# A change to a kernel

A Trainium2 kernel in Tile for eight cores. Each change is traced through the code before it is run; then its result is given, and at the end why.

## The inputs

From the reference program:

~~~python
kernel_name = 'mk_xattn_ffn_d1_seqx_r4_6b7252'
~~~

The reference program's inputs, by name, type and shape, before any split over the cores:

~~~text
x: bfloat16 [2, 512, 1024]
ctx_4096: bfloat16 [2, 1024, 1024]
L0_xattn_x1_scale: bfloat16 [1]
L0_xattn_x1_zp: bfloat16 [1]
L0_xattn_x2_scale: bfloat16 [1]
L0_xattn_x2_zp: bfloat16 [1]
L0_ffn_gate_w: bfloat16 [8, 1024]
L0_ffn_base_w: bfloat16 [1024, 1024]
L0_ffn_base_b: bfloat16 [1024]
L0_ffn_lora_A: bfloat16 [8, 16, 1024]
L0_ffn_lora_B: bfloat16 [8, 1024, 16]
~~~

## The kernel

This version passes the check below.

~~~python
from concourse import bass, mybir
from concourse.libnrt import PhysicalAddress, get_dma_mask_from_physical, logical_to_physical_core_id
from concourse.masks import make_identity
F32 = mybir.dt.float32
BF16 = mybir.dt.bfloat16
F16 = mybir.dt.float16
ALU = mybir.AluOpType
AF = mybir.ActivationFunctionType
ET = mybir.EngineType
P = 128
D = 1024
E = 8
R = 16
EPS = 1e-5
OFF = 1024.0
HALF = 512
Q = 256
AG = R + 1
QR = 32
CQ = (1, 0, 2, 3)
def input_shard_spec():
    return {
        "x": ("core_a", ("core_b", "hbm"), None),
        "ctx_4096": ("core_a", None, None),
        "L0_ffn_lora_B": (None, ("core_a", "core_b", "hbm"), None),
        "L0_ffn_lora_A": (("core_a", "core_b", "hbm"), None, None),
        "L0_ffn_gate_w": (("core_a", "core_b", "hbm"), None),
    }
def _phys(logical, arm):
    return logical_to_physical_core_id(logical % 128, arm.node_id_4, trn_type="TRN2")
def kernel(tc, ins, outs):
    nc = tc.nc
    out = outs[0][:, :, :].flatten_outer_dims()
    x = ins["x"][:, :, :].flatten_outer_dims()
    ctx = ins["ctx_4096"][:, :, :].flatten_outer_dims()
    W = ins["L0_ffn_base_w"][:, :]
    Bv = ins["L0_ffn_base_b"]
    A = ins["L0_ffn_lora_A"][:, :, :]
    LB, G = ins["L0_ffn_lora_B"][:, :, :], ins["L0_ffn_gate_w"][:, :]
    sc = [ins[f"L0_xattn_{n}"] for n in ("x1_scale", "x2_scale", "x2_zp", "x1_zp")]
    v, s, g, pe, sy = nc.vector, nc.scalar, nc.gpsimd, nc.tensor, nc.sync
    with (
        tc.sbuf_pool(name="const", bufs=1) as cp,
        tc.sbuf_pool(name="work", bufs=1) as wp,
        tc.psum_pool(name="pst", bufs=3) as pst,
        tc.psum_pool(name="psm", bufs=1) as psm,
    ):
        def col(nm, n=1, dt=F32):
            return cp.tile([P, n], dt, name=nm)
        eva = wp.tile([P, 8, 9, AG + 1], BF16, name="eva")
        ev = [wp.tile([P, 8, 8, QR], BF16, name=f"ev{q}") for q in range(4)]
        BT = wp.tile([P, 8, 1, P], BF16, name="BT")
        res = [wp.tile([P, 8, Q], BF16, name=f"res{q}") for q in range(4)]
        mine = [wp.tile([P, Q], BF16, name=f"mine{q}") for q in range(4)]
        srow = cp.tile([1, 4], BF16, name="srow")
        idh = cp.tile([P, P], F16, name="idh")
        W2 = 2 * QR
        wa = wp.tile([W2 + AG, D], BF16, name="wa")
        def load_scal(eng, i):
            eng.dma_start(srow[:, i : i + 1], sc[i][:].rearrange("(a b) -> a b", b=1))
        with tc.manual_schedule():
            for i in (0, 3):
                load_scal(g, i)
            g.dma_start(wa[W2 + R :, :], G)
            zt = cp.tile([P, HALF], BF16, name="zt")
            v.memset(zt[:], 0.0)
            bvt = wp.tile([P, D], BF16, name="bvt")
            v.memset(bvt[:], 0.0)
            g.dma_start(bvt[0:1], Bv[:].rearrange("(a b) -> a b", a=1))
            make_identity(nc, idh[:])
        with (
            tc.manual_schedule(),
            tc.collective(
                replica_groups=[list(range(8))],
                shared_outs=[t[:] for t in [eva, BT] + ev + res],
                sems=14,
            ) as cc,
        ):
            nhalf = col("nhalf")
            v.memset(nhalf[:], -0.5)
            R2 = cp.tile([P, P], BF16, name="R2")
            v.memset(R2[:], 0.0)
            ws = wp.tile([P, D], BF16, name="ws")
            v.memset(ws[2 * QR :], 0.0)
            onesm = cp.tile([P, P], BF16, name="onesm")
            v.memset(onesm[:], 1.0)
            sha = wp.tile([P, 9, QR + AG + 1], BF16, name="sha")
            v.memset(sha[:, :, QR + AG :], 0.0)
            xt = wp.tile([P, D], BF16, name="xt")
            cv = ctx.rearrange("(h p j) n -> p h j n", h=2, j=4)
            ct = [wp.tile([P, 2, D], BF16, name=f"ct{c}") for c in range(4)]
            lbt = wp.tile([P, E, R], BF16, name="lbt")
            def load_ctx(lo, hi):
                c, n = lo // 2048, hi - lo
                sy.dma_start(
                    ct[c][:].rearrange("p j n -> p (j n)")[:, lo % 2048 : lo % 2048 + n],
                    cv[:, c // 2].rearrange("p j n -> p (j n)")[:, lo % 4096 : lo % 4096 + n],
                )
            Wv = W.rearrange("(q r i) d -> q r i d", q=4, i=QR)
            def load_w(eng, dst, pair):
                pid = eng.partition_id()
                eng.dma_start(dst, Wv[pair : pair + 2, bass.ds(pid, 1)].rearrange("q r i d -> q (r i) d"))
            for h in range(2):
                sy.dma_start(xt[:, h * HALF : (h + 1) * HALF], x[:, h * HALF : (h + 1) * HALF])
            load_ctx(0, 1408)
            load_scal(sy, 1)
            load_scal(sy, 2)
            load_ctx(1408, 2048)
            load_ctx(2 * D, 3 * D)
            sy.dma_start(wa[W2 : W2 + R, :], A.rearrange("e r d -> (e r) d"))
            for j in range(3, 8):
                load_ctx(j * D, (j + 1) * D)
            warm = col("warm")
            s.activation(warm[:], zt[:, 0:1], AF.Sigmoid)
            onesc = col("onesc", 1, F16)
            v.memset(onesc[:], 1.0)
            onesr = cp.tile([1, P], BF16, name="onesr")
            v.memset(onesr[:], 1.0)
            wmean = cp.tile([P, 8, QR], BF16, name="wmean")
            v.memset(wmean[:], 0.0)
            v.memset(wa[0:1, 0:Q], 0.0)
            load_w(s, wa[0:W2], 0)
            sy.dma_start(lbt[:], LB.rearrange("e p r -> p e r"))
            load_w(sy, ws[0:W2], 2)
            idb = cp.tile([P, P], BF16, name="idb")
            dummy = psm.tile([P, HALF], F32, name="o1")
            def keep_warm(n):
                for _ in range(n):
                    pe.matmul(dummy[:], zt[:, 0:P], zt[:], start=True, stop=True)
            smt = psm.tile([P, HALF], F32, name="sm")
            scal = psm.tile([P, 8], F32, name="o0")
            keep_warm(7)
            pe.matmul(scal[:, 0:3], onesr[:], srow[:, 0:3], start=True, stop=True)
            st1 = cp.tile([P, 2, 6], F32, name="st1")
            for h in range(2):
                v.bn_stats(st1[:, h, :], xt[:, h * HALF : (h + 1) * HALF])
            mv1 = col("mv1", 2)
            v.bn_aggr(mv1[:], st1[:])
            rs = col("rs", 2)
            zo = col("zo", 2)
            sv = col("sv")
            rs1, z1o, rs2, z2o = rs[:, 0:1], zo[:, 0:1], rs[:, 1:2], zo[:, 1:2]
            rstd1 = col("rstd1")
            ve1 = col("ve1")
            nm1 = col("nm1")
            v.tensor_scalar(ve1[:], mv1[:, 1:2], EPS, None, op0=ALU.add)
            g.tensor_tensor(rstd1[:], ve1[:], nhalf[:], op=ALU.pow)
            v.reciprocal(rs[:], scal[:, 0:2])
            v.tensor_scalar(z2o, scal[:, 2:3], OFF, None, op0=ALU.add)
            v.tensor_copy(sv[:], scal[:, 0:1])
            keep_warm(1)
            v.tensor_scalar(nm1[:], mv1[:, 0:1], -1.0, None, op0=ALU.mult)
            rcs, cs0, hif, ff, cs = (col(nm) for nm in ("rcs", "cs0", "hif", "ff", "cs"))
            hib = col("hib", 1, BF16)
            L = cp.tile([P, P], BF16, name="L")
            v.tensor_mul(rcs[:], rs1, rs2)
            v.tensor_mul(cs0[:], sv[:], scal[:, 1:2])
            pe.matmul(smt[:, 0:1], onesr[:], srow[:, 3:4], start=True, stop=True)
            keep_warm(1)
            v.tensor_copy(hib[:], rcs[:])
            nz1 = col("nz1")
            q2 = [wp.tile([P, 2, D], F16, name=f"q2_{c}") for c in range(4)]
            def p1(eng, b, lo=0, hi=D):
                o_, i_ = q2[b // 2][:, b % 2, lo:hi], ct[b // 2][:, b % 2, lo:hi]
                if eng is s:
                    s.activation(o_, i_, AF.Identity, scale=rs2, bias=z2o)
                else:
                    eng.tensor_scalar(o_, i_, rs2, z2o, op0=ALU.mult, op1=ALU.add)
            y = [psm.tile([P, HALF], F32, name=f"y{h}") for h in range(2)]
            q1 = wp.tile([P, D], F16, name="q1")
            q1T = wp.tile([P, 2, 4, P], F16, name="q1T")
            def p2(b, lo=0, hi=D):
                o_ = q2[b // 2][:, b % 2, lo:hi]
                v.tensor_scalar(o_, o_, OFF, OFF + 255.0, op0=ALU.max, op1=ALU.min)
            def mm1(b, hs=(0, 1)):
                for h in hs:
                    pe.matmul(
                        y[h][:],
                        q1T[:, b // 4, b % 4, :],
                        q2[b // 2][:, b % 2, h * HALF : (h + 1) * HALF],
                        start=False,
                        stop=b == 7,
                    )
            a1 = col("a1")
            v.tensor_mul(a1[:], rstd1[:], rs1)
            v.tensor_scalar(z1o, smt[:, 0:1], OFF, None, op0=ALU.add)
            v.tensor_copy(hif[:], hib[:])
            nb1 = col("nb1")
            v.tensor_scalar(nb1[:], nm1[:], a1[:], z1o, op0=ALU.mult, op1=ALU.add)
            v.tensor_copy(idb[:], idh[:])
            p1(s, 0)
            p1(g, 1)
            shw = wp.tile([P, 3, 8, QR], BF16, name="shw")
            tpa = pst.tile([P, 8, W2 + AG + 1], BF16, name="tp")
            for k in range(8):
                pe.transpose(tpa[:, k, 0 : W2 + AG], wa[:, k * P : (k + 1) * P], idb[0 : W2 + AG, 0 : W2 + AG])
            lg = smt[:, P : P + E * R].rearrange("p (e r) -> p e r", r=R)
            rsum = scal[:, 4:5]
            wsum = smt[:, 272 : 272 + QR + AG]
            tpq = [pst.tile([P, 4, P], F16, name="tp") for _ in range(2)]
            def quant(eng, h):
                sl = slice(h * HALF, (h + 1) * HALF)
                eng.tensor_scalar(q1[:, sl], xt[:, sl], a1[:], nb1[:], op0=ALU.mult, op1=ALU.add)
            def clamp(h):
                sl = slice(h * HALF, (h + 1) * HALF)
                v.tensor_scalar(q1[:, sl], q1[:, sl], OFF, OFF + 255.0, op0=ALU.max, op1=ALU.min)
                for j in range(4):
                    pe.transpose(tpq[h][:, j, :], q1[:, bass.ds(h * HALF + j, P, step=4)], idh[:])
            quant(v, 0)
            v.tensor_mul(ff[:], cs0[:], hif[:])
            quant(g, 1)
            clamp(0)
            v.tensor_scalar(L[:], idb[:], hif[:], None, op0=ALU.mult)
            for h in range(2):
                sl = slice(h * HALF, (h + 1) * HALF)
                pe.matmul(y[h][:], L[:], xt[:, sl], start=True, stop=False)
            p1(g, 3)
            p1(s, 2, 0, HALF)
            s.copy(sha[:, 0:8, 0 : QR + AG], tpa[:, :, QR : W2 + AG])
            p1(s, 2, HALF, D)
            p2(0)
            def put_q1T(lo, hi):
                v.tensor_scalar(q1T[:, 0, lo:hi], tpq[0][:, lo:hi], z1o, ff[:], op0=ALU.subtract, op1=ALU.mult)
            v.scalar_tensor_tensor(nz1[:], z1o, -1.0, ff[:], op0=ALU.mult, op1=ALU.mult)
            put_q1T(0, 2)
            for k in range(8):
                pe.matmul(wsum, onesm[:], sha[:, k, 0 : QR + AG], start=k == 0, stop=k == 7)
            mm1(0)
            clamp(1)
            p2(1)
            mm1(1)
            p1(s, 4, 0, HALF + Q)
            put_q1T(2, 4)
            p2(2)
            def add_rsum(lo, hi):
                for k in range(lo, hi):
                    pe.matmul(rsum, q1T[:, k // 4, k % 4, :], onesc[:], start=k == 0, stop=k == 7)
            add_rsum(0, 4)
            mm1(2)
            wdiag = cp.tile([QR, QR], F32, name="wdiag")
            wcol = cp.tile([QR, 1], F32, name="wcol")
            v.scalar_tensor_tensor(
                wdiag[:], wsum[0:QR, 0:QR], 1.0, idb[0:QR, 0:QR], op0=ALU.mult, op1=ALU.mult, accum_out=wcol[:]
            )
            p2(3)
            mm1(3)
            s.activation(q1T[:, 1], tpq[1][:], AF.Identity, scale=ff[:], bias=nz1[:])
            s.copy(sha[:, 8, QR : QR + AG], wsum[:, QR:])
            v.tensor_copy(sha[0:QR, 8, QR + AG :], wcol[:])
            p1(g, 4, HALF + Q, D)
            def send(i, dst, src):
                return cc.remote_dma_broadcast_einops(
                    dst, src, remote_sem=cc.sems[i], repeat="R p k q -> S p R k q", local_sem=cc.sems[3]
                )
            p1(g, 5, HALF, D)
            p1(g, 6, HALF, D)
            inc = send(0, eva[:], sha[:, :, QR:])
            p1(g, 7, HALF + Q, D)
            p2(4)
            mm1(4)
            p1(v, 5, 0, HALF)
            add_rsum(4, 8)
            p1(s, 6, 0, HALF)
            for h in (1, 0):
                p2(5, h * HALF, (h + 1) * HALF)
                mm1(5, (h,))
            v.reciprocal(cs[:], hif[:])
            p1(v, 7, 0, HALF)
            p1(s, 7, HALF, HALF + Q)
            s.copy(shw[:, 0], tpa[:, :, 0:QR])
            ecs = col("ecs")
            s.activation(R2[0:1], onesr[:], AF.Identity, scale=hif[0:1])
            s.activation(ecs[:], hif[:], AF.Square, scale=EPS**0.5)
            for h in range(2):
                p2(6, h * HALF, (h + 1) * HALF)
                mm1(6, (h,))
            sbt = cp.tile([P, 1, P], BF16, name="sbt")
            tpt = pst.tile([P, P], BF16, name="tp")
            tpw = psm.tile([P, 2, 8, QR], BF16, name="o1")
            def turn_w():
                for c in range(2):
                    for k in range(8):
                        rows = slice(c * QR, (c + 1) * QR)
                        pe.transpose(tpw[:, c, k], ws[:, k * P : (k + 1) * P], idb[:, rows])
            mrx = col("mrx")
            v.tensor_mul(mrx[:], mv1[:, 0:1], hif[:])
            nz2o = col("nz2o")
            v.tensor_scalar(nz2o[:], z2o, -1.0, None, op0=ALU.mult)
            for h in range(2):
                p2(7, h * HALF, (h + 1) * HALF)
                mm1(7, (h,))
            ctr = col("ctr")
            v.tensor_scalar(ctr[:], rsum, nz2o[:], mrx[:], op0=ALU.mult, op1=ALU.subtract)
            pe.transpose(tpt[:], lbt[:].rearrange("p e r -> p (e r)"), idb[:])
            turn_w()
            inc += send(0, ev[0][:], sha[:, 0:8, 0:QR])
            cc.wait_inc(cc.sems[0], inc, acquire=[eva[:], ev[0][:]])
            inc = send(1, ev[1][:], shw[:, 0])
            xr = wp.tile([P, D], BF16, name="xr")
            ss = col("ss", 2)
            v.tensor_scalar(xr[:, 0:HALF], y[0][:], ctr[:], None, op0=ALU.add, op1=ALU.add, accum_out=ss[:, 0:1])
            s.activation(xr[:, HALF:], y[1][:], AF.Identity, bias=ctr[:], accum_out=ss[:, 1:2])
            g.tensor_tensor(
                wmean[0:QR],
                idb[0:QR, 0:QR].unsqueeze(1).broadcast_to([QR, 8, QR]),
                eva[0:QR, :, 8, AG:].broadcast_to([QR, 8, QR]),
                op=ALU.mult,
            )
            ncz = col("ncz")
            corr = col("corr")
            v.tensor_mul(ncz[:], nz2o[:], cs[:])
            v.tensor_scalar(sbt[:, 0], tpt[:], 2.0, None, op0=ALU.mult)
            v.tensor_copy(shw[:, 1], tpw[:, 0])
            inc += send(1, BT[:], sbt[:])
            cc.wait_inc(cc.sems[1], inc, acquire=[ev[1][:], BT[:]])
            nmean = col("nmean")
            v.tensor_scalar(nmean[:], ss[:, 0:1], ss[:, 1:2], -1.0 / D, op0=ALU.add, op1=ALU.mult)
            v.tensor_mul(corr[:], rsum, ncz[:])
            junk = wp.tile([P, D], BF16, name="junk")
            vv = col("vv")
            s.activation(junk[:], xr[:], AF.Square, scale=D**-0.5, accum_out=vv[:])
            inc = send(2, ev[2][:], shw[:, 1])
            xrT = wp.tile([P, 8, P], BF16, name="xrT")
            def turn(h):
                tpx = pst.tile([P, 4, P], BF16, name="tp")
                for k in range(4):
                    pe.transpose(tpx[:, k, :], xr[:, (h * 4 + k) * P : (h * 4 + k + 1) * P], idb[:])
                v.tensor_copy(xrT[:, h * 4 : h * 4 + 4], tpx[:])
            turn(0)
            turn(1)
            dmean = cp.tile([P, P], BF16, name="dmean")
            m2 = col("m2")
            g.tensor_mul(m2[:], nmean[:], nmean[:])
            g.tensor_scalar(dmean[:], idb[:], nmean[:], 0.0, op0=ALU.mult, op1=ALU.add)
            v.tensor_copy(shw[:, 2], tpw[:, 1])
            g.tensor_scalar(m2[:], m2[:], -1.0, ecs[:], op0=ALU.mult, op1=ALU.add)
            rstd = col("rstd")
            vs = col("vs")
            g.tensor_add(vs[:], vv[:], m2[:])
            g.tensor_tensor(rstd[:], vs[:], nhalf[:], op=ALU.pow)
            def add_bias(lo, hi):
                h, sl = lo // HALF, slice(lo % HALF, (hi - 1) % HALF + 1)
                pe.matmul(y[h][:, sl], R2[:], bvt[:, lo:hi], start=False, stop=True, skip_group_check=True)
            add_bias(0, HALF)
            add_bias(HALF, HALF + Q)
            x2b = wp.tile([P, D], F32, name="x2b")
            def put_x2b(lo, hi):
                h, sl = lo // HALF, slice(lo % HALF, (hi - 1) % HALF + 1)
                s.activation(x2b[:, lo:hi], y[h][:, sl], AF.Identity, scale=cs[:], bias=corr[:])
            mbs = cp.tile([P, P], BF16, name="mbs")
            mb = psm.tile([P, P], F32, name="o1")
            cc.wait_inc(cc.sems[2], inc, acquire=[ev[2][:]])
            inc = send(7, ev[3][:, :, 0:4], shw[:, 2, 0:4])
            put_x2b(Q, HALF)
            lgg = pst.tile([P, E], F32, name="tp")
            def gates(ks):
                for k in ks:
                    pe.matmul(
                        lgg[:], dmean[:] if k == 8 else xrT[:, k, :], eva[:, :, k, R : R + 1], start=k == 0, stop=k == 7
                    )
            def lows(ks):
                for k in ks:
                    pe.matmul(
                        lg, dmean[:] if k == 8 else xrT[:, k, :], eva[:, :, k, 0:R], start=k == 0, stop=k == 7
                    )
            gates(range(4))
            lows(range(4))
            gates((8, 4, 5, 6, 7))
            lows((8, 4))
            pe.matmul(mb[:], onesm[:], dmean[:], start=True, stop=True)
            lows((5, 6, 7))
            s.copy(mbs[:], mb[:])
            o = [psm.tile([P, Q], F32, name=nm) for nm in ("o0", "o1", "y0", "y1")]
            xnT = wp.tile([P, 8, P], BF16, name="xnT")
            def mm2(q, ks=range(8)):
                for k in ks:
                    pe.matmul(o[q][:], (xnT if q else xrT)[:, k, :], ev[q][:, :, k, :], start=k == 0, stop=False)
                if not q and ks[-1] == 7:
                    pe.matmul(o[q][:], mbs[:], wmean[:], start=False, stop=False)
            top = col("top", 8)
            v.max(top[:], lgg[:])
            gl = col("gl", E)
            v.tensor_scalar(gl[:], lgg[:], 2.0, None, op0=ALU.mult)
            wm = col("wm", E)
            v.tensor_tensor(wm[:], lgg[:], top[:, 1:2].broadcast_to([P, E]), op=ALU.is_ge)
            z = col("z", E)
            v.scalar_tensor_tensor(
                z[:], gl[:], top[:, 0:1], top[:, 1:2].broadcast_to([P, E]), op0=ALU.subtract, op1=ALU.subtract
            )
            lowm = cp.tile([P, E, R], BF16, name="lowm")
            v.tensor_mul(lowm[:], lg, wm[:].unsqueeze(2).broadcast_to([P, E, R]))
            mm2(0, range(5))
            def centre(eng, lo, hi):
                eng.tensor_tensor(
                    xnT[:, lo:hi], xrT[:, lo:hi], mbs[:].unsqueeze(1).broadcast_to([P, hi - lo, P]), op=ALU.add
                )
            centre(g, 4, 8)
            centre(v, 0, 3)
            tpl = pst.tile([P, P], BF16, name="tp")
            pe.transpose(tpl[:], lowm[:].rearrange("p e r -> p (e r)"), idb[:])
            sg = cp.tile([P, E, R], F16, name="sg")
            s.activation(sg[:], z[:].unsqueeze(2).broadcast_to([P, E, R]), AF.Sigmoid, scale=rstd[:])
            lowT = cp.tile([P, P], BF16, name="lowT")
            v.tensor_copy(lowT[:], tpl[:])
            mm2(0, (5,))
            put_x2b(0, Q)
            sgT = pst.tile([P, P], F16, name="tp")
            pe.transpose(sgT[:], sg[:].rearrange("p e r -> p (e r)"), idh[:])
            mm2(0, (6, 7))
            wlT = cp.tile([P, P], BF16, name="wlT")
            v.tensor_mul(wlT[:], lowT[:], sgT[:])
            centre(v, 3, 4)
            def finish(q):
                cl = slice(CQ[q] * Q, (CQ[q] + 1) * Q)
                pe.matmul(o[q][:].rearrange("p (r d) -> p r d", r=2), wlT[:], BT[:, 2 * CQ[q] : 2 * CQ[q] + 2, 0, :], start=False, stop=True)
                v.scalar_tensor_tensor(mine[q][:], o[q][:], rstd[:], x2b[:, cl], op0=ALU.mult, op1=ALU.add)
            def sem(q, r):
                if r >= 4:
                    return cc.sems[(4, 5, 6, 0)[q]]
                if q < 2 and r == 1:
                    return cc.sems[12 + q]
                return cc.sems[8 + q]
            def target(arm):
                me = arm.logical % 8
                dst = _phys(arm.logical - me, arm)
                return me, PhysicalAddress.from_phys(dst), get_dma_mask_from_physical(arm.pa.phys, dst)
            def result(arm, q):
                me, pa, mask = target(arm)
                cc.remote_dma(
                    res[q][:, me, :],
                    mine[q][:],
                    remote_sem=sem(q, me),
                    pid=pa.pnc,
                    routing_id=pa.rid,
                    dma_engine_mask=mask,
                    local_sem=cc.sems[3],
                )
            mm2(1, (0,))
            finish(0)
            for arm in tc.SwitchCoreId([ET.Pool]):
                if arm.logical % 8:
                    result(arm, 0)
            inc += send(7, ev[3][:, :, 4:8], shw[:, 2, 4:8])
            cc.wait_inc(cc.sems[7], inc, acquire=[ev[3][:]])
            mm2(1, (1, 2, 4, 5, 6, 7, 3))
            finish(1)
            add_bias(HALF + Q, D)
            put_x2b(HALF, D)
            for q in (2, 3):
                mm2(q)
                finish(q)
            outv = out.rearrange("(r p) f -> p r f", p=P)
            sources = [sha[:], shw[:], sbt[:]] + [m[:] for m in mine]
            for arm in tc.SwitchCoreId([ET.Pool, ET.SP, ET.Activation]):
                me = arm.logical % 8
                base = arm.logical - me
                if me:
                    for q in (1, 2, 3):
                        result(arm, q)
                    cc.wait_inc(
                        cc.sems[3],
                        7 * g.remote_dma_broadcast_local_sem_inc + 4 * target(arm)[2].bit_count(),
                        acquire_for_writing=sources,
                        block_collective=True,
                    )
                else:
                    bits = [0] + [
                        get_dma_mask_from_physical(_phys(base + r, arm), arm.pa.phys).bit_count()
                        for r in range(1, 8)
                    ]
                    def store(eng, q, lo, hi):
                        src = res[q][:, lo:hi] if lo else mine[q][:].unsqueeze(1)
                        if lo:
                            cc.wait_inc(sem(q, lo), sum(bits[lo:hi]), acquire=[src])
                        eng.dma_start(outv[:, lo:hi, CQ[q] * Q : (CQ[q] + 1) * Q], src)
                    for eng, q, lo, hi in (
                        (g, 0, 0, 1),
                        (g, 0, 1, 2),
                        (g, 1, 0, 1),
                        (sy, 0, 2, 4),
                        (g, 1, 1, 2),
                        (sy, 0, 4, 8),
                        (s, 1, 2, 4),
                        (sy, 1, 4, 8),
                        (g, 2, 0, 1),
                        (g, 3, 0, 1),
                        (sy, 2, 1, 4),
                        (sy, 2, 4, 8),
                        (sy, 3, 1, 4),
                        (sy, 3, 4, 8),
                    ):
                        store(eng, q, lo, hi)
                    cc.wait_inc(
                        cc.sems[3],
                        7 * g.remote_dma_broadcast_local_sem_inc,
                        acquire_for_writing=sources[:3],
                        block_collective=True,
                    )
~~~

## The check

Each version is built for the chip and then run in the instruction-level simulator with its race detector on. The run must end, and the outputs must be finite and agree with the reference within bounds. A version can fail by a data race, a semaphore race, a deadlock, NaN or inf, wrong values, a read of memory that it has not written, or a refusal by the build. The simulator fills memory that was never written with NaN and refuses most reads of bytes that still belong to an earlier tile. Tile gives a tile its slot at its first write; tiles of one tag take their slots in the order in which the code first writes them, while other ready work may be reordered; a deadlock over slots is found when the kernel is built.

## Change 1, to the kernel above

~~~diff
--- before.py
+++ after.py
@@ -142,14 +142,15 @@
             rs1, z1o, rs2, z2o = rs[:, 0:1], zo[:, 0:1], rs[:, 1:2], zo[:, 1:2]
             rstd1 = col("rstd1")
             ve1 = col("ve1")
-            nm1 = col("nm1")
             v.tensor_scalar(ve1[:], mv1[:, 1:2], EPS, None, op0=ALU.add)
             g.tensor_tensor(rstd1[:], ve1[:], nhalf[:], op=ALU.pow)
+            v.tensor_copy(idb[:], idh[:])
             v.reciprocal(rs[:], scal[:, 0:2])
             v.tensor_scalar(z2o, scal[:, 2:3], OFF, None, op0=ALU.add)
             v.tensor_copy(sv[:], scal[:, 0:1])
             keep_warm(1)
-            v.tensor_scalar(nm1[:], mv1[:, 0:1], -1.0, None, op0=ALU.mult)
+            nrs = col("nrs")
+            v.scalar_tensor_tensor(nrs[:], mv1[:, 0:1], -1.0, rs1, op0=ALU.mult, op1=ALU.mult)
             rcs, cs0, hif, ff, cs = (col(nm) for nm in ("rcs", "cs0", "hif", "ff", "cs"))
             hib = col("hib", 1, BF16)
             L = cp.tile([P, P], BF16, name="L")
@@ -184,10 +185,8 @@
             a1 = col("a1")
             v.tensor_mul(a1[:], rstd1[:], rs1)
             v.tensor_scalar(z1o, smt[:, 0:1], OFF, None, op0=ALU.add)
-            v.tensor_copy(hif[:], hib[:])
             nb1 = col("nb1")
-            v.tensor_scalar(nb1[:], nm1[:], a1[:], z1o, op0=ALU.mult, op1=ALU.add)
-            v.tensor_copy(idb[:], idh[:])
+            v.scalar_tensor_tensor(nb1[:], nrs[:], rstd1[:], z1o, op0=ALU.mult, op1=ALU.add)
             p1(s, 0)
             p1(g, 1)
             shw = wp.tile([P, 3, 8, QR], BF16, name="shw")
@@ -207,6 +206,7 @@
                 for j in range(4):
                     pe.transpose(tpq[h][:, j, :], q1[:, bass.ds(h * HALF + j, P, step=4)], idh[:])
             quant(v, 0)
+            v.tensor_copy(hif[:], hib[:])
             v.tensor_mul(ff[:], cs0[:], hif[:])
             quant(g, 1)
             clamp(0)
~~~

### Trace

1. The hunks, in order.
- Hunk 1a drops `nm1 = col("nm1")` and its `v.tensor_scalar` write: a [P,1] F32 tile in pool `cp`.
- Hunk 1b moves `v.tensor_copy(idb[:], idh[:])` up, to sit after the `rstd1` pow and before `v.reciprocal(rs[:], ...)`.
- Hunk 1c adds `nrs` ([P,1] F32, `cp`), written by `v.scalar_tensor_tensor` from `mv1[:, 0:1]`, -1.0 and `rs1`.
- Hunk 2a drops the `hif` copy before `nb1`.
- Hunk 2b computes `nb1` from `nrs`, `rstd1` and `z1o`.
- Hunk 2c is the removed side of 1b.
- Hunk 3 puts the `hif` copy after `quant(v, 0)`, before `ff`.
- No semaphore index, PSUM tag or shape changes.

2. Does any line still name `nm1`? Its only reader was the old `nb1` line, which now reads `nrs[:]`. The name is gone from both ends, so there is no undefined name and no unwritten tile.

3. Does the `idb` copy now run before its sources exist? `idb = cp.tile(...)` is created before `dummy`, above the new position. `idh` is filled by `make_identity(nc, idh[:])` in the first scheduled block, earlier in the code. Tile tracks that read-after-write and makes VectorE wait.

4. Can that earlier wait close a cycle? VectorE order is now `ve1`, `idb` copy, `reciprocal(rs)`. The copy needs only `make_identity`. Before it in the first block stand GpSimd DMA issues, one of which needs `v.memset(bvt[:], 0.0)`, a VectorE instruction that precedes it. GpSimd's next step, `g.tensor_tensor(rstd1[:], ve1[:], ...)`, needs `ve1`, which is ahead of the copy. Nothing before `make_identity` needs a VectorE result from after the copy. There is no cycle.

5. Is `idb` read between the two positions? Its first reader in code order is the `tpa` transpose loop with `idb[0 : W2 + AG, 0 : W2 + AG]`, after both positions. `L`, `wdiag`, `tpt`, `tpw` and `wmean` come later still. `idb` has its own tag with one buffer and one writer, so no slot is reused.

6. Are `nrs`'s operands written? `mv1` comes from `v.bn_aggr(mv1[:], st1[:])`. `rs1` is `rs[:, 0:1]`, written by `v.reciprocal(rs[:], scal[:, 0:2])`, which stands above the `nrs` line. The output and both tensor inputs are [P,1] F32 in SBUF, and both inputs start at partition 0. The Trainium skill's VectorE page describes a hang when two SBUF inputs start in different quadrants; here they share one. The -1.0 is an immediate. The instruction is legal.

7. Are consecutive VectorE dependencies covered? The skill's VectorE page warns that DRAIN does not protect a same-engine read-after-write. `rs` to `nrs` has `z2o` and `sv` between them; `z1o` to `nb1` is now adjacent, because the `hif` copy no longer separates them. In Tile the RAW edge between `z1o`'s write and `nb1`'s read is recorded and the semaphore emitted; a manual schedule fixes the order, and other adjacent pairs such as `ve1`/`rstd1` have their edges tracked likewise. The same covers the adjacent `hif` and `ff`.

8. Is `nb1` the same value? Before: `nm1*a1 + z1o` = (-mean)·(rstd1·rs1) + z1o. Now: `nrs*rstd1 + z1o` = (-mean·rs1)·rstd1 + z1o. The argument order is in0 `nrs`, scalar `rstd1`, in1 `z1o`, with `mult` then `add`. Only fp32 association differs. At worst an element on a rounding boundary moves one step in `q1`, which is a small error. `rstd1` is a [P,1] F32 pointer scalar, written by GpSimd before `a1` already needs it. `a1` is kept for both `quant` calls.

9. Does moving `hif` leave an early reader? Between the old and new places stand `nb1`, `p1(s, 0)`, `p1(g, 1)`, the `tpa` transposes and `quant(v, 0)`. `p1` reads `rs2` and `z2o`; `quant` reads `a1` and `nb1`. None reads `hif`. The first reader is `v.tensor_mul(ff[:], cs0[:], hif[:])`, one line below the new place; `L`, `cs`, `R2`, `ecs` and `mrx` follow. `hib` is written once, so its value is unchanged.

10. PSUM: are accesses moved against TensorE writes? The new or moved instructions touch SBUF only. The reads of `scal` and `smt` keep their relative places, and the TensorE sequence is unchanged. Space: one four-byte column replaces another.

11. Weighing: every moved write still precedes its first reader, and the algebra holds. The riskiest new access is `nb1`'s read of `nrs`, closed by the `nrs` line placed after `v.reciprocal(rs[:], ...)`. The forecast is a pass.

Verdict before the run: it passes the check (chance of passing: 96 in 100).

### Result

The version passed the check.

## Why change 1 passed

A near version read memory that it had not written, or went out of bounds:

~~~text
concourse.bass_interp.WorkerFailure: Worker process crashed during simulation: 1 (exit code 1), 2 (exit code 1), 3 (exit code 1), 4 (exit code 1), 5 (exit code 1), 6 (exit code 1), 7 (exit code 1), 8 (exit code 1)
Worker 1 raised RuntimeError: Attempt to read data for sbuf tensor idb_188 (id: 40) accessed memory that's uninitialized
(The other workers' errors are in this exception's `raised`, and on stderr.)
~~~

From that version to this one:

~~~diff
--- before.py
+++ after.py
@@ -145,4 +145,5 @@
             v.tensor_scalar(ve1[:], mv1[:, 1:2], EPS, None, op0=ALU.add)
             g.tensor_tensor(rstd1[:], ve1[:], nhalf[:], op=ALU.pow)
+            v.tensor_copy(idb[:], idh[:])
             v.reciprocal(rs[:], scal[:, 0:2])
             v.tensor_scalar(z2o, scal[:, 2:3], OFF, None, op0=ALU.add)
@@ -207,5 +208,4 @@
             quant(v, 0)
             v.tensor_copy(hif[:], hib[:])
-            v.tensor_copy(idb[:], idh[:])
             v.tensor_mul(ff[:], cs0[:], hif[:])
             quant(g, 1)
~~~

The edit moves the only write of `idb`, and that is where the change could most easily have broken. In code order the first reader is the loop `pe.transpose(tpa[:, k, 0 : W2 + AG], ..., idb[0 : W2 + AG, 0 : W2 + AG])`. It reads an 81 by 81 corner (64 + 17) eight times, and it stands before `quant(v, 0)`. The line that keeps it right is `v.tensor_copy(idb[:], idh[:])` after the `rstd1` pow, ahead of that loop. Its source `idh` is filled by `make_identity(nc, idh[:])` in the first scheduled block.

The near version put the same copy after `v.tensor_copy(hif[:], hib[:])`, below the transposes. A write that comes later in the code gives an earlier read nothing to wait for, so the simulator reported `sbuf tensor idb_188` as uninitialized. The message does not name the reader, but the `tpa` loop is the only reader of `idb` above the copy in the near version. The deciding rule comes from the code order and the message: the writer of a tile must precede its first reader.

The other moves keep that order. `nrs` is written after `v.reciprocal(rs[:], ...)` and read by `nb1`. The `hif` copy precedes its first reader, `ff`. The new `nb1` only reassociates the product.

On a chip. No chip run of this version is shown, and a pass in the simulator leaves that open.

The trace in hindsight. The forecast was right. Step 5 decided it, naming the `tpa` loop as the first reader of `idb`, and step 3 placed the source earlier. Step 11 named another access, `nb1`'s read of `nrs`, as the riskiest, though the near run failed on `idb`.

Step 7 is false in "other adjacent pairs such as `ve1`/`rstd1`", offered among consecutive VectorE instructions: `rstd1` is written by `g.tensor_tensor`, so that pair crosses from VectorE to GpSimd. Its claim that "a manual schedule fixes the order" rested on builder behaviour that the printed lines do not define. The pass settles, for the simulator, that the adjacent `z1o` and `nb1` are ordered.

To carry over. When a change moves the only write of a shared constant such as `idb`, find its first reader in code order and check that the write still stands above it.
